# A change to a kernel

A Trainium2 kernel in raw Bass. Each change is traced through the code before it is run; then its result is given, and at the end why.

## The inputs

From the reference program:

~~~python
kernel_name = 'mk_cond_resid_d2_seqx_r4_6ac99e'
_drawn_inputs = setup_inputs
def setup_inputs(seed: int=0):
    np.random.seed(seed)
    _w = jnp.asarray
    def _rec_inputs():
        import jax
        import jax.numpy as jnp
        _rk = jax.random.key(seed)
        x = -0.000125 + 0.9999 * jax.random.normal(jax.random.fold_in(_rk, 1), (16, 256, 256), jnp.float32)
        _lenS = 256 - jax.random.randint(jax.random.fold_in(_rk, 7), (16,), 0, max(1, 256 // 4) + 1, jnp.int32)
        _lenS2 = 256 - jax.random.randint(jax.random.fold_in(_rk, 8), (16,), 0, max(1, 256 // 4) + 1, jnp.int32)
        cond_1024 = jax.random.uniform(jax.random.fold_in(_rk, 11), (16, 256), jnp.float32, 0.0, 0.999927)
        return (x, cond_1024)
    x, cond_1024 = _rec_inputs()
    def _L0_cond_setup():
        import jax, jax.numpy as jnp
        import numpy as np
        DT = 0.001
        key = jax.random.key(seed)
        k1, k2 = jax.random.split(key)
        inputs = jax.random.normal(k1, (16, 512, 256), dtype=jnp.float32)
        initial_state = jax.random.uniform(k2, (16, 256), dtype=jnp.float32)
        return {'inputs': inputs, 'initial_state': initial_state}
    _L0_cond_all = _L0_cond_setup()
    _L0_cond_in = {k: v for k, v in _L0_cond_all.items() if k in ()}
    del _L0_cond_all
    def _L1_cond_setup():
        import jax, jax.numpy as jnp
        import numpy as np
        D, HS, HE, E, K = (256, 512, 256, 8, 2)
        B, T = (4, 256)
        N_SHARED = 1
        key = jax.random.key(seed)
        ks = jax.random.split(key, 9)
        g = lambda k, shape, s: jax.random.normal(k, shape, jnp.float32) * s
        return {'x': g(ks[0], (B, T, D), 1.0), 't_emb': g(ks[1], (B, D), 1.0), 'router_W': g(ks[2], (2 * D, E), 0.01), 'router_bias': jnp.zeros((E,), jnp.float32), 'w1': g(ks[3], (D, HS), 0.02), 'w3': g(ks[4], (D, HS), 0.02), 'w2': g(ks[5], (HS, D), 0.02), 'W1e': g(ks[6], (E, D, HE), 0.02), 'W2e': g(ks[7], (E, HE, D), 0.02)}
    _L1_cond_all = _L1_cond_setup()
    _L1_cond_in = {k: v for k, v in _L1_cond_all.items() if k in ('router_W', 'router_bias', 'w1', 'w3', 'w2', 'W1e', 'W2e')}
    del _L1_cond_all
    return {'x': x, 'cond_1024': cond_1024, 'L1_cond_router_W': _L1_cond_in['router_W'], 'L1_cond_router_bias': _L1_cond_in['router_bias'], 'L1_cond_w1': _L1_cond_in['w1'], 'L1_cond_w3': _L1_cond_in['w3'], 'L1_cond_w2': _L1_cond_in['w2'], 'L1_cond_W1e': _L1_cond_in['W1e'], 'L1_cond_W2e': _L1_cond_in['W2e']}
def setup_inputs(seed=0):
    import zlib
    import numpy as np
    out = dict(_drawn_inputs(seed))
    spreads = {'L1_cond_router_bias': (0.0, 0.646)}
    factors = {'L1_cond_router_W': 5.024, 'L1_cond_W1e': 4.891, 'L1_cond_W2e': 4.037}
    for name, (base, spread) in spreads.items():
        noise = np.random.default_rng([zlib.crc32(name.encode()), seed]).standard_normal(out[name].shape)
        drawn = base * np.exp(spread * noise) if base else spread * noise
        out[name] = jnp.asarray(drawn.astype(out[name].dtype))
    for name, factor in factors.items():
        out[name] = (out[name] * factor).astype(out[name].dtype)
    return out
~~~

## The kernel

This version passes the check below. Parts that the changes do not touch are left out, as marked.

~~~python
import concourse.bass as bass
from concourse import mybir
from contextlib import ExitStack
P = 128
T = 256
GT = 512
CHUNK = 1024
HALF = CHUNK // 2
STAGE_END = (8, 24, 40, 72)
def build_spiking_moe(nc, x_t, cond_t, router_w, router_b, w_all, out, x_slots, y_rows):
    F32 = mybir.dt.float32
    F32R = mybir.dt.float32r
# ... lines 13 to 16 left out
    CC, _, N = x_t.shape
    C = CC * P
    NB = cond_t.shape[2]
    E = router_b.shape[0]
    NG = N // GT
    NS = NG // 2
    BG = GT // T
    TT = GT // P
    NT = N // P
    ROUTES = NG // 2
    RT = NT // ROUTES
# ... lines 28 to 35 left out
    STAGES = len(STAGE_END)
    PADS = 15
    XR = 4
    UNITS = NT // 2
# ... lines 40 to 51 stand in the diff
    for n, end in enumerate(STAGE_END[:-1]):
        assert end * P <= 2 * (n + 1) * RT * P - E * (P - 1) + P - 1
    ctx = ExitStack()
    with ctx:
        def sb(name, shape, dt=F32):
            return ctx.enter_context(nc.sbuf_tensor(name, shape, dt))
        def sem(name):
            return ctx.enter_context(nc.semaphore(name))
# ... lines 60 to 66 stand in the diff
        x1k = [sb(f"x1_{n}", [P, CC, GT]) for n in range(4)]
        front = sb("front", [P, 3, CC, W])
        x_hi = sb("x_hi", [P, CC, GT], F32R)
        x_lo = sb("x_lo", [P, CC, GT], F32R)
        parts = sb("parts", [P, 8, GT], F32R)
        works = sb("works", [P, 2 + SB, GT])
# ... lines 73 to 85 stand in the diff
        zeros = sb("zeros", [P, C])
        nowhere = sb("nowhere", [P, 2 * E, 2])
        logit = sb("logit", [P, RT, E])
        score = sb("score", [P, NT, E])
# ... lines 90 to 94 left out
        first = sb("first", [P, RT])
# ... lines 96 to 102 left out
        token = sb("token", [P, NT])
# ... lines 104 to 111 left out
        row_e = sb("row_e", [P, E + 1])
        row_d = sb("row_d", [P, E])
# ... lines 114 to 119 stand in the diff
        row_i = sb("row_i", [1, 2 * STEPS], I32)
        pad_i = sb("pad_i", [P, E], I32)
        chosen = sb("chosen", [P, 2, NT])
        denom = sb("denom", [P, NT])
        denom_e = sb("denom_e", [P, NT])
        recip = sb("recip", [P, NT])
# ... lines 126 to 148 left out
        hot_g = [past, past_d]
        yv = [w_raw_e[:, n, 0:CHUNK].rearrange("p (q c) -> p q c", q=4) for n in range(2)]
        yv += [front_flat[:, n * 4 * C:(n + 1) * 4 * C].rearrange("p (q c) -> p q c", q=4) for n in range(YR - 2)]
        ps = [ctx.enter_context(nc.psum_tensor(f"ps{n}", [P, GT], F32)) for n in range(4)]
        ps_d = [ctx.enter_context(nc.psum_tensor(f"ps_d{n}", [P, GT], F32)) for n in range(2)]
# ... lines 154 to 165 stand in the diff
        s_crw = sem("cond_rw_made")
        s_cl = sem("cond_logit_summed")
        s_clc = sem("cond_logit_kept")
# ... lines 169 to 174 left out
        s_spike = sem("spikes_made")
        s_x1 = sem("x1_made")
# ... lines 177 to 183 stand in the diff
        s_xev = sem("x1_rows_copied")
        s_route = sem("route_step")
        s_prefix = sem("prefixes_made")
        s_ranks = sem("ranks_summed")
        s_taken = sem("ranks_taken")
# ... lines 189 to 192 left out
        s_scat = [sem(f"x1_rows_scattered{n}") for n in range(ROUTES)]
# ... lines 194 to 200 left out
        s_base = sem("base_made")
        s_xg = [sem(f"tiles_loaded{n}") for n in range(XR)]
# ... lines 203 to 216 left out
        s_out = sem("out_stored")
        UNIT_AT = (0, 1, 2, 3, 4, 5, 6, 7, 8, 9, 10, 11, 14, 15, 12, 13)
        CONSTS, GATE_STEPS = 21, 12
        def after(engine, semaphore, value):
            if value > 0:
                engine.wait_ge(semaphore, value)
        def rows_at(g):
            return TT * (g % NS)
        def home_of(g):
            return TT * (NS + g) if g < NS else TT * (g - NS)
        def stage_of(s):
            return sum(2 * s >= end for end in STAGE_END)
        def hid_of(g, b):
            return first_hid[:, b, :] if g == NS and b < 2 else hid[:, b, :]
        block = ctx.enter_context(nc.Block())
        @block.sync
        def _(sp):
            def load_x(g, c):
                n = g % 4
# ... lines 236 to 243 stand in the diff
            row_of = {}
            def load_rows(s):
# ... lines 246 to 251 left out
            def clear_pads(a):
                sp.wait_ge(s_list, STAGES)
                sp.wait_ge(s_const, CONSTS)
                _, loaded = nc.values_load_multi_w_load_instructions(
                    pad_i[0:1, a:a + 2], engines=[mybir.EngineType.SP], min_val=0, max_val=DUMMY - P)
                for n in range(2):
                    sp.dma_start(x_slots[bass.ds(loaded[n], P), 0:C], zeros[:, :]).then_inc(s_pad, 16)
                    sp.dma_start(x_slots[bass.ds(loaded[n], P), C:CW], nowhere[:, a + n, :]).then_inc(s_pad, 16)
            def load_tiles(s):
                n = stage_of(s)
                if s == 0 or stage_of(s - 1) < n:
                    sp.wait_ge(s_list, n + 1)
                    sp.wait_ge(s_scat[n], 16 * 2 * RT)
# ... lines 265 to 267 left out
                if s < XR:
                    sp.wait_ge(s_wneg, NCHUNK)
# ... lines 270 to 273 left out
                for u in range(2):
                    sp.dma_start(xg[:, s % XR, u, :], x_slots[bass.ds(row_of[2 * s + u], P), :]
                                 ).then_inc(s_xg[s % XR], 16)
            def load_y(n):
                u = UNIT_AT[n]
                after(sp, s_comb, n - YR + 1)
                if n == YR - 1:
                    sp.wait_ge(s_down, NS * SB + 2)
                sp.dma_start(yv[n % YR].rearrange("p (t k) c -> p t k c", t=2),
                             y_rows[bass.ds(u * 4 * P, 4 * P), :].rearrange("(t p k) c -> p t k c", t=2, p=P)
                             ).then_inc(s_yv[n % YR], 16)
            def store_out(n):
                u = UNIT_AT[n]
                sp.wait_ge(s_comb, n + 1)
                if u // 2 == NG - 1:
# ... lines 289 to 298 stand in the diff
            sp.dma_start(rw[:, :, :], router_w).then_inc(s_small, 16)
            sp.dma_start(rb[:, :], router_b.partition_broadcast(P)).then_inc(s_small, 16)
            for c in range(CC):
                load_x(1, c)
            sp.wait_ge(s_wplo, 16)
            sp.dma_start(w_down[:, :], w_all[:, NCHUNK * CHUNK:(NCHUNK + 1) * CHUNK]).then_inc(s_wdown, 16)
            for c in range(CC):
                load_x(2, c)
            sp.wait_ge(s_wlo[1], 16)
            for c in range(CC):
                load_x(3, c)
            sp.wait_ge(s_const, CONSTS)
            dummy = x_slots[bass.ds(DUMMY, E * P), :].rearrange("(t p) c -> p t c", p=P)
            sp.dma_start(dummy[:, :, 0:C], zeros[:, :].unsqueeze(1).to_broadcast([P, E, C])).then_inc(s_dummy, 16)
            sp.dma_start(dummy[:, :, C:CW], nowhere[:, E:2 * E, :]).then_inc(s_dummy, 16)
# ... lines 314 to 337 left out
        def _(pool):
# ... lines 339 to 342 left out
            def add_w(k):
                cols = slice(k * CHUNK, (k + 1) * CHUNK)
                pool.wait_ge(s_wneg, k + 1)
                nc.gpsimd.dma_start(w_lo[:, cols], w_all[:, cols], accum_op=ALU.add).then_inc(s_wlo[k], 16)
            def add_half(first, sem_made, sem_lo):
                cols = slice(first, first + HALF)
                pool.wait_ge(sem_made, 1)
                nc.gpsimd.dma_start(w_lo[:, cols], w_all[:, cols], accum_op=ALU.add).then_inc(sem_lo, 16)
# ... lines 351 to 360 left out
            def scatter(r, first=0, end=RT):
                pool.wait_ge(s_slot, r + 1)
                for t in range(first, end):
                    g = (r * RT + t) // TT
                    if r < 2:
# ... lines 366 to 376 stand in the diff
                for u in range(2):
                    nc.gpsimd.indirect_dma_start(
                        y_rows, bass.IndirectOffsetOnAxis(ap=y_row[:, 2 * s + u:2 * s + u + 1], axis=0),
                        y_sb[s % YB][:, u * C:(u + 1) * C], None).then_inc(s_yst[s % YB], 16)
            nc.gpsimd.memset(mask[:, :], 1.0).then_inc(s_const, 1)
            nc.gpsimd.memset(by_batch(rates[0])[:, :, 0:1], 0.0).then_inc(s_const, 1)
# ... lines 383 to 389 stand in the diff
            nc.gpsimd.memset(nowhere[:, :, :], 0.0).then_inc(s_const, 1)
            nc.gpsimd.memset(member[0][:, :, 0:1], 0.0).then_inc(s_const, 1)
            nc.gpsimd.memset(done_t[:, :], 0.0).then_inc(s_const, 1)
# ... lines 393 to 401 stand in the diff
            nc.gpsimd.iota(back_e[:, :], pattern=[[-1, E]], base=E, channel_multiplier=0,
                           allow_small_or_imprecise_dtypes=True).then_inc(s_const, 1)
# ... lines 404 to 410 stand in the diff
            nc.gpsimd.memset(same_e[:, :, 0:1], 0.0).then_inc(s_const, 1)
            add_half(0, s_wpneg, s_wplo)
# ... lines 413 to 442 left out
        def _(act_e):
# ... lines 444 to 456 left out
            def split_w(k):
                act_e.wait_ge(s_w[k], 16)
# ... lines 459 to 461 left out
                nc.scalar.activation(w_lo[:, cols], raw, ACT.Copy, scale=-1.0).then_inc(s_wneg, 1)
            def split_half(first, sem_raw, sem_made):
                act_e.wait_ge(sem_raw, 16)
                cols = slice(first, first + HALF)
                nc.scalar.activation(w_hi[:, cols], w_raw_s[:, 0, cols], ACT.Copy)
                nc.scalar.activation(w_lo[:, cols], w_raw_s[:, 0, cols], ACT.Copy, scale=-1.0).then_inc(sem_made, 1)
            def split(g):
                act_e.wait_ge(s_x1, g + 1)
                after(act_e, s_up, g * SB)
                after(act_e, s_xlo, g)
                nc.scalar.activation(x_hi[:, :, :], x1k[g % 4][:, :, :], ACT.Copy).then_inc(s_xhi, 1)
            def split_first():
                act_e.wait_ge(s_x1, 1)
                for c in range(CC):
# ... lines 476 to 487 stand in the diff
            def silu(g, b):
                act_e.wait_ge(s_up, g * SB + b + 1)
                after(act_e, s_hid, g * SB + b - 1)
                nc.scalar.activation(act[:, b % 2, :], ps[2 * (b % 2)][:, :], ACT.Silu).then_inc(s_act, 1)
            def cond_kept():
                act_e.wait_ge(s_cl, 1)
                nc.scalar.activation(cond_logit[:, :, :].rearrange("p b e -> p (b e)"), ps_r[:, PS_COND:GT],
                                     ACT.Copy).then_inc(s_clc, 1)
# ... lines 496 to 503 stand in the diff
                    elif at == 2:
                        split_w(2)
                    elif at == 3:
                        round_up(2, 0)
                    elif at == 4:
                        round_up(2, 1)
                    elif at == 5:
                        make_rates(3, 0)
                        make_rates(3, 1)
# ... lines 513 to 538 stand in the diff
                    elif at == 2:
                        split_w(6)
                    elif at == 3:
                        make_rates(5, 0)
# ... lines 543 to 570 stand in the diff
                        silu(g, b)
                    if g < NS:
                        beside(g, 2 * b)
                    if g < NS:
# ... lines 575 to 577 left out
            def experts_beside(s):
# ... lines 579 to 598 stand in the diff
                for s in range(STEPS + 3):
                    if s < STEPS:
                        act_e.wait_ge(s_ext, s + 1)
                        after(act_e, s_eup, s - 1)
                        nc.scalar.activation(xt_hi[s % 2].rearrange("p c s -> p (c s)"), ps_x[s % 2][:, :],
                                             ACT.Copy).then_inc(s_exhi, 1)
                    if 1 <= s <= STEPS:
                        act_e.wait_ge(s_eup, s)
                        after(act_e, s_eht, s - 2)
                        nc.scalar.activation(gelu[:, (s - 1) % 2, :], ps[1][:, :], ACT.Gelu).then_inc(s_ege, 1)
                    if 2 <= s <= STEPS + 1:
                        act_e.wait_ge(s_eht, s - 1)
                        after(act_e, s_edn, s - 3)
                        nc.scalar.activation(ht_hi[s % 2].rearrange("p c s -> p (c s)"), ps_h[s % 2][:, :],
                                             ACT.Copy).then_inc(s_ehhi, 1)
                    if 3 <= s:
                        act_e.wait_ge(s_edn, s - 2)
                        after(act_e, s_yst[(s - 3) % YB], 32 * ((s - 3) // YB))
                        if s - 3 == SB:
                            act_e.wait_ge(s_x1, NG)
                        nc.scalar.activation(y_sb[(s - 3) % YB], ps[3][:, :], ACT.Copy).then_inc(s_ey, 1)
# ... lines 620 to 643 left out
        def _(dve):
            route_n = [0]
            gate_n = [0]
            def step_done(ins):
                route_n[0] += 1
                ins.then_inc(s_route, 1)
            def step_before():
                dve.wait_ge(s_route, route_n[0])
# ... lines 652 to 665 left out
            def spike(g):
                dve.wait_ge(s_floor, g + 1)
                rows = front[:, 2, :, :].rearrange("p c (b t) -> p (c b) t", b=BG).bitcast(I32)
                nc.vector.tensor_tensor(all_spikes, rows[:, :, 1:T + 1], rows[:, :, 0:T],
                                        ALU.subtract).then_inc(s_spike, 1)
            def new_x1(g):
                dve.wait_ge(s_spike, g + 1)
                x1 = x1k[g % 4][:, :, :].rearrange("p c (b t) -> p (c b) t", b=BG)
                nc.vector.scalar_tensor_tensor(x1, all_spikes, PER_SPIKE, x1, ALU.mult, ALU.add).then_inc(s_x1, 1)
# ... lines 675 to 682 left out
            def front_x1(g):
# ... lines 684 to 686 left out
                yield 1.22
# ... lines 688 to 699 stand in the diff
            def one_hot(r, k, scores_in):
                step_before()
                step_done(nc.vector.tensor_reduce(best[:, :], scores_in[:, :, :], axis=AX.X, op=ALU.max))
                yield 0.2
                step_before()
# ... lines 705 to 719 left out
            def choose(r):
                tiles = slice(r * RT, (r + 1) * RT)
                dve.wait_ge(s_score, r + 1)
                step_done(nc.vector.tensor_tensor(sel[:, :, :], score[:, tiles, :],
                                                  rb[:, :].unsqueeze(1).to_broadcast([P, RT, E]), ALU.add))
                yield 0.2
                yield from one_hot(r, 0, sel)
                step_before()
# ... lines 728 to 736 stand in the diff
                                                         ALU.mult, ALU.add))
                yield 0.2
                yield from one_hot(r, 1, sel_2)
                step_before()
                step_done(nc.vector.tensor_tensor(member[r % 2][:, :, 1:RT + 1],
# ... lines 742 to 746 left out
                nc.vector.tensor_tensor_scan(prefix[:, :, :].rearrange("p e t -> p (e t)"),
                                             same_e[:, :, :].rearrange("p e t -> p (e t)"),
                                             member[r % 2][:, :, :].rearrange("p e t -> p (e t)"), 0.0,
                                             ALU.mult, ALU.add).then_inc(s_prefix, 1)
                yield 0.25
            def place(r):
                tiles = slice(r * RT, (r + 1) * RT)
                dve.wait_ge(s_ranks, r + 1)
                nc.vector.tensor_tensor(slot_e[:, :, :], ps_r[:, PS_RANK:PS_TOTAL].rearrange("p (e t) -> p e t", e=E),
                                        first_e[:, 0:E].unsqueeze(2).to_broadcast([P, E, RT]),
                                        ALU.add).then_inc(s_taken, 1)
# ... lines 758 to 778 left out
            def tile_list(n):
                last = n == STAGES - 1
# ... lines 781 to 879 left out
            def split_first():
                for c in range(CC):
# ... lines 882 to 885 left out
                    nc.vector.tensor_tensor(x_lo[:, c, :], x1k[0][:, c, :], x_hi[:, c, :].bitcast(F32),
# ... lines 887 to 893 stand in the diff
                    dve.wait_ge(s_scat[g // 2], 16 * 2 * RT)
# ... lines 895 to 902 stand in the diff
                u = UNIT_AT[n]
                par, seen, at = n % YR, n // YR + 1, home_of(u // 2) + 2 * (u % 2)
                if u // 2 < NG - 1:
                    dve.wait_ge(s_base, 2 * (u // 2 + 1))
                else:
                    dve.wait_ge(s_scat[u // 4], 16 * 2 * RT)
                dve.wait_ge(s_gate, GATE_STEPS)
                dve.wait_ge(s_yv[par], 16 * seen)
                for k in range(2):
# ... lines 912 to 918 stand in the diff
                    last.then_inc(s_cmid if k == 0 else s_comb, 1)
# ... lines 920 to 1053 left out
            for g in range(NS, NG):
                if g > NS:
                    finish(g - 1)
                shared(g, fill_late)
# ... lines 1058 to 1063 stand in the diff
                return nc.tensor.matmul(out, x_hi, w_lo, start=False, stop=stop, skip_group_check=True)
            def w_ready(k):
                pe.wait_ge(s_wneg, k + 1)
                pe.wait_ge(s_wlo[k], 16)
            def up(g, b, halves=(0, 1)):
                after(pe, s_hid, g * SB + b - 1)
                for half in halves:
                    for c in range(CC):
                        col = UP_S + ((b * 2 + half) * CC + c) * P
                        wh, wl = w_hi[:, col:col + P], w_lo[:, col:col + P]
                        last = three(ps[2 * (b % 2) + half][:, :], wh, wl, x_hi[:, c, :], x_lo[:, c, :],
                                     c == 0, c == CC - 1)
                if 1 in halves:
                    last.then_inc(s_up, 1)
            def down(g, b):
                pe.wait_ge(s_hid, g * SB + b + 1)
                if b == 0:
                    after(pe, s_base, 2 * g)
                for t in range(TT):
                    last = nc.tensor.matmul(ps_d[t // 2][:, (t % 2) * C:(t % 2 + 1) * C], hid_of(g, b)[:, t * P:(t + 1) * P],
# ... lines 1084 to 1126 stand in the diff
                    pe.wait_ge(s_part, 2)
                    pe.wait_ge(s_wpneg, 1)
                    pe.wait_ge(s_wplo, 16)
                if g != NS:
# ... lines 1131 to 1142 stand in the diff
                down(g, 0)
# ... lines 1144 to 1181 stand in the diff
                    pe.wait_ge(s_list, stage_of(s) + 1)
                _, loaded = nc.values_load_multi_w_load_instructions(
# ... lines 1184 to 1188 left out
            def products(bank, hi, lo, s, first):
                for u in range(2):
                    e = weights_of[2 * s + u]
                    for c in range(CC):
                        col = e + (EXP + first + c * C)
                        last = three(bank[:, u * C:(u + 1) * C], hi[:, c, u * P:(u + 1) * P],
                                     lo[:, c, u * P:(u + 1) * P], w_hi[:, bass.ds(col, C)],
                                     w_lo[:, bass.ds(col, C)], c == 0, c == CC - 1)
                return last
            def to_channels(s):
                pe.wait_ge(s_xg[s % XR], 32 * (s // XR + 1))
                after(pe, s_exlo, s - 1)
# ... lines 1201 to 1226 stand in the diff
                pe.wait_ge(s_hid, NS * SB)
                for s in range(STEPS + 3):
                    if s % 2 == 0 and s < STEPS:
                        load_experts(s)
                    if s == 1:
                        pe.wait_ge(s_base, 2 * NS)
                    if s < STEPS:
                        to_channels(s)
                    if 1 <= s <= STEPS:
# ... lines 1236 to 1241 stand in the diff
                        for u in range(2):
# ... lines 1243 to 1249 stand in the diff
                        pe.wait_ge(s_ege, STEPS)
                        up(NS, 0, (0,))
                    if 3 <= s:
                        pe.wait_ge(s_ehlo, s - 2)
                        after(pe, s_ey, s - 3)
                        products(ps[3], ht_hi[(s - 3) % 2], ht_lo[(s - 3) % 2], s - 3, CC * C).then_inc(s_edn, 1)
# ... lines 1256 to 1258 left out
            pe.wait_ge(s_const, CONSTS)
# ... lines 1260 to 1266 left out
def kernel(**inputs):
# ... lines 1268 to 1272 left out
    B, seq, C = x.shape
    CC = C // P
    N = B * seq
    w1, w3, w2 = f["L1_cond_w1"], f["L1_cond_w3"], f["L1_cond_w2"]
    w1e, w2e = f["L1_cond_W1e"], f["L1_cond_W2e"]
    E = w1e.shape[0]
# ... lines 1279 to 1306 left out
~~~

## The check

Each version is built for the chip and then run in the instruction-level simulator with its race detector on. The run must end, and the outputs must be finite and agree with the reference within bounds. A version can fail by a data race, a semaphore race, a deadlock, NaN or inf, wrong values, a read of memory that it has not written, or a refusal by the build. The simulator fills memory that was never written with NaN and refuses most reads of bytes that still belong to an earlier tile.

## Change 1, to the kernel above

~~~diff
--- before.py
+++ after.py
@@ -40,12 +40,14 @@
     YR = 5
     YB = 10
     CW = C + 2
+    RW = C + 2 * E
+    LW = P + E
     DT = 0.001
     PER_SPIKE = 999.99993896484375
     THIRD = 1.0 / 3.0
     W = BG * (T + 1)
     LONGEST = max(b - a for a, b in zip((0,) + STAGE_END, STAGE_END))
-    PS_RANK = 2 * RT * E
+    PS_RANK = RW
     PS_TOTAL = PS_RANK + RT * E
     PS_COND = GT - NB * E
     assert STAGE_END[-1] * P >= 2 * N + E * (P - 1) and NG == 8 and ROUTES == STAGES
@@ -60,7 +62,7 @@
         w_hi = sb("w_hi", [P, NCHUNK * CHUNK], F32R)
         w_lo = sb("w_lo", [P, NCHUNK * CHUNK], F32R)
         w_down = sb("w_down", [P, CHUNK])
-        base = sb("base", [P, NT, CW])
+        base = sb("base", [P, NT, RW])
         w_raw_s = base[:, NT - 4 * SHARED_CHUNKS:NT, :].rearrange("p (k t) c -> p k (t c)", k=SHARED_CHUNKS)
         xg = sb("xg", [P, XR, 2, CW])
         w_raw_e = xg[:, :, :, :].rearrange("p (k r) u c -> p k (r u c)", k=2)
@@ -73,13 +75,13 @@
         rw = sb("rw", [P, 2 * CC, E])
         rb = sb("rb", [P, E])
         cond = sb("cond", [P, CC, NB])
-        cond_rw = sb("cond_rw", [P, CC, NB, E])
         cond_logit = sb("cond_logit", [P, NB, E])
         mask = sb("mask", [P, W])
-        ident = sb("ident", [P, P])
+        mix = sb("mix", [P, LW + E])
+        ident = mix[:, E:LW]
         earlier = sb("earlier", [P, P])
-        count = sb("count", [P, P])
-        count_p = sb("count_p", [P, P])
+        count = sb("count", [P, LONGEST])
+        count_p = sb("count_p", [P, LONGEST])
         first_e = sb("first_e", [P, E + 1])
         back_e = sb("back_e", [P, E])
         same_e = sb("same_e", [P, E, RT + 1])
@@ -114,6 +116,7 @@
         taken = sb("taken", [P, E])
         past = sb("past", [P, LONGEST, E])
         past_d = sb("past_d", [P, LONGEST, E])
+        cond_rw = past[:, 0:CC * NB, :].rearrange("p (c b) e -> p c b e", c=CC)
         past_n = sb("past_n", [P, LONGEST])
         past_r = sb("past_r", [P, LONGEST])
         exp_i = sb("exp_i", [1, 2 * STEPS], I32)
@@ -154,12 +157,14 @@
         ps_x, ps_h = [ps[0], ps_d[0]], [ps[2], ps_d[1]]
         ps_r = ctx.enter_context(nc.psum_tensor("ps_r", [P, GT], F32))
         ps_t = ctx.enter_context(nc.psum_tensor("ps_t", [P, GT], F32))
+        ps_row = [ps_t, ps_r]
         s_w = [sem(f"w_loaded{n}") for n in range(NCHUNK)]
         s_wneg = sem("minus_w_hi_made")
         s_wlo = [sem(f"w_lo_made{n}") for n in range(NCHUNK)]
         s_wpart = sem("w_first_half_loaded")
         s_wpneg = sem("minus_w_hi_first_half_made")
         s_wplo = sem("w_lo_first_half_made")
+        s_mix = sem("mix_loaded")
         s_small = sem("small_loaded")
         s_cond = sem("cond_loaded")
         s_const = sem("const_made")
@@ -177,7 +182,6 @@
         s_part = sem("first_x_parts_made")
         s_xhi = sem("x_hi_made")
         s_xlo = sem("x_lo_made")
-        s_logit = sem("logits_summed")
         s_lsum = sem("logits_kept")
         s_score = sem("scores_made")
         s_xt = sem("x1_transposed")
@@ -236,8 +240,7 @@
                 if g >= 4:
                     sp.wait_ge(s_xhi, g - 3)
                     sp.wait_ge(s_xlo, g - 3)
-                    sp.wait_ge(s_logit, g - 3)
-                    sp.wait_ge(s_xt, 2 * (g - 3))
+                    sp.wait_ge(s_xt, TT * (g - 3))
                 sp.dma_start(x1k[n][:, c, :], x_t[c, :, bass.ds(g * GT, GT)]).then_inc(s_x[n][c], 16)
             def load_w(k):
                 sp.dma_start(w_raw_s[:, k, 0:CHUNK], w_all[:, k * CHUNK:(k + 1) * CHUNK]).then_inc(s_w[k], 16)
@@ -289,10 +292,12 @@
                     sp.wait_ge(s_base, u + 1)
                 at = home_of(u // 2) + 2 * (u % 2)
                 sp.dma_start(out[bass.ds(u * 2 * P, 2 * P), :].rearrange("(t p) c -> p t c", p=P),
-                             base[:, bass.ds(at, 2), 0:C]).then_inc(s_out, 16)
+                             base[:, bass.ds(at, 2), E:E + C]).then_inc(s_out, 16)
             load_x(0, 0)
             sp.dma_start(cond[:, :, :], cond_t).then_inc(s_cond, 16)
             load_x(0, 1)
+            sp.dma_start(mix[:, 0:E], router_w[:, 0, :]).then_inc(s_mix, 16)
+            sp.dma_start(mix[:, LW:LW + E], router_w[:, 1, :]).then_inc(s_mix, 16)
             sp.dma_start(w_raw_s[:, 0, 0:HALF], w_all[:, 0:HALF]).then_inc(s_wpart, 16)
             sp.dma_start(w_raw_s[:, 0, HALF:CHUNK], w_all[:, HALF:CHUNK]).then_inc(s_w[0], 16)
             load_w(1)
@@ -366,11 +371,11 @@
                         shared_step(1 + r + (t + 4) // 8, (t + 4) % 8)
                     else:
                         expert_step((3 if r == 2 else 10) + t // 2, t % 2 == 1)
-                    pool.wait_ge(s_xev, 2 * g + 1 + t % TT // 2)
+                    pool.wait_ge(s_xev, TT * g + t % TT + 1)
                     for k in range(2):
                         nc.gpsimd.indirect_dma_start(
                             x_slots, bass.IndirectOffsetOnAxis(ap=slot_i[:, k, r * RT + t:r * RT + t + 1], axis=0),
-                            base[:, rows_at(g) + t % TT, :], None).then_inc(s_scat[r], 16)
+                            base[:, rows_at(g) + t % TT, E:E + CW], None).then_inc(s_scat[r], 16)
             def scatter_y(s):
                 pool.wait_ge(s_ey, s + 1)
                 pool.wait_ge(s_yrow, 2 * (s + 1))
@@ -383,7 +388,7 @@
             nc.gpsimd.memset(by_batch(rates[1])[:, :, 0:1], 0.0).then_inc(s_const, 1)
             pool.wait_ge(s_const, 1)
             nc.gpsimd.memset(by_batch(mask[:, :])[:, :, 0:1], 0.0).then_inc(s_const, 1)
-            nc.gpsimd.memset(ident[:, :], 0.0).then_inc(s_const, 1)
+            nc.gpsimd.memset(ident, 0.0).then_inc(s_const, 1)
             nc.gpsimd.memset(earlier[:, :], 1.0).then_inc(s_const, 1)
             nc.gpsimd.memset(same_e[:, :, :], 1.0).then_inc(s_const, 1)
             nc.gpsimd.memset(zeros[:, :], 0.0).then_inc(s_const, 1)
@@ -393,9 +398,9 @@
             nc.gpsimd.memset(left[:, :], 0.0).then_inc(s_const, 1)
             nc.gpsimd.iota(token[:, :], pattern=[[2 * P, NT]], base=0, channel_multiplier=2,
                            allow_small_or_imprecise_dtypes=True).then_inc(s_const, 1)
-            nc.gpsimd.iota(count[:, :], pattern=[[1, P]], base=0, channel_multiplier=0,
+            nc.gpsimd.iota(count[:, :], pattern=[[1, LONGEST]], base=0, channel_multiplier=0,
                            allow_small_or_imprecise_dtypes=True).then_inc(s_const, 1)
-            nc.gpsimd.iota(count_p[:, :], pattern=[[P, P]], base=0, channel_multiplier=0,
+            nc.gpsimd.iota(count_p[:, :], pattern=[[P, LONGEST]], base=0, channel_multiplier=0,
                            allow_small_or_imprecise_dtypes=True).then_inc(s_const, 1)
             nc.gpsimd.iota(first_e[:, :], pattern=[[SPACE, E + 1]], base=0, channel_multiplier=0,
                            allow_small_or_imprecise_dtypes=True).then_inc(s_const, 1)
@@ -404,7 +409,7 @@
             pool.wait_ge(s_const, 17)
             nc.gpsimd.iota(nowhere[:, :, 0], pattern=[[P, 2 * E]], base=2 * N, channel_multiplier=1,
                            allow_small_or_imprecise_dtypes=True).then_inc(s_const, 1)
-            nc.gpsimd.affine_select(out=ident[:, :], in_=ident[:, :], compare_op=ALU.not_equal, fill=1.0,
+            nc.gpsimd.affine_select(out=ident, in_=ident, compare_op=ALU.not_equal, fill=1.0,
                                     base=0, pattern=[[-1, P]], channel_multiplier=1).then_inc(s_const, 1)
             nc.gpsimd.affine_select(out=earlier[:, :], in_=earlier[:, :], compare_op=ALU.is_gt, fill=0.0,
                                     base=0, pattern=[[1, P]], channel_multiplier=-1).then_inc(s_const, 1)
@@ -476,12 +481,14 @@
                     nc.scalar.activation(x_hi[:, c, :], x1k[0][:, c, :], ACT.Copy).then_inc(
                         s_xhi if c == CC - 1 else s_part, 1)
             def copy_rows(g, r):
-                act_e.wait_ge(s_xt, 2 * g + r + 1)
-                if g >= NS:
-                    act_e.wait_ge(s_scat[(g - NS) // 2], 16 * 2 * RT)
-                    act_e.wait_ge(s_base, 2 * (g - NS + 1))
-                nc.scalar.activation(base[:, bass.ds(rows_at(g) + 2 * r, 2), 0:C],
-                                     ps_t[:, :].rearrange("p (t c) -> p t c", t=2), ACT.Copy).then_inc(s_xev, 1)
+                for t in range(2):
+                    n = TT * g + 2 * r + t
+                    act_e.wait_ge(s_xt, n + 1)
+                    if g >= NS:
+                        act_e.wait_ge(s_scat[(g - NS) // 2], 16 * 2 * RT)
+                        act_e.wait_ge(s_base, 2 * (g - NS + 1))
+                    nc.scalar.activation(base[:, rows_at(g) + 2 * r + t, :], ps_row[t][:, 0:RW],
+                                         ACT.Copy).then_inc(s_xev, 1)
             def scores(r):
                 act_e.wait_ge(s_lsum, r + 1)
                 nc.scalar.activation(score[:, r * RT:(r + 1) * RT, :], logit[:, :, :], ACT.Sigmoid).then_inc(s_score, 1)
@@ -496,8 +503,8 @@
             def beside(g, at):
                 if g == 0:
                     if at == 0:
+                        cond_kept()
                         copy_rows(0, 1)
-                        cond_kept()
                     elif at == 1:
                         make_rates(2, 0)
                         make_rates(2, 1)
@@ -513,26 +520,30 @@
                     elif at == 7:
                         split(1)
                         copy_rows(1, 0)
+                        copy_rows(1, 1)
                         scores(0)
                         split_w(3)
-                        copy_rows(1, 1)
                 elif g == 1:
                     if at == 0:
                         round_up(3, 0)
                     elif at == 1:
                         round_up(3, 1)
+                    elif at == 2:
+                        copy_rows(2, 0)
                     elif at == 3:
                         split_w(4)
                     elif at == 5:
                         make_rates(4, 0)
                         make_rates(4, 1)
+                    elif at == 6:
+                        copy_rows(2, 1)
                     elif at == 7:
                         split(2)
+                        copy_rows(3, 0)
                         round_up(4, 0)
                         round_up(4, 1)
-                        copy_rows(2, 0)
+                        copy_rows(3, 1)
                         split_w(5)
-                        copy_rows(2, 1)
                 elif g == 2:
                     if at == 0:
                         scores(1)
@@ -543,28 +554,28 @@
                         make_rates(5, 1)
                     elif at == 5:
                         split_w(7)
-                    elif at == 6:
-                        copy_rows(3, 0)
                     elif at == 7:
                         split(3)
                         round_up(5, 0)
                         round_up(5, 1)
-                        copy_rows(3, 1)
                         split_w(8)
                 elif g == 3:
-                    if at == 2:
+                    if at == 0:
+                        copy_rows(4, 0)
+                    elif at == 2:
+                        copy_rows(4, 1)
                         split_w(9)
                     elif at == 4:
                         make_rates(6, 0)
                         make_rates(6, 1)
                     elif at == 5:
-                        copy_rows(4, 0)
+                        copy_rows(5, 0)
                     elif at == 6:
                         round_up(6, 0)
+                        copy_rows(5, 1)
                     elif at == 7:
                         scores(2)
                         round_up(6, 1)
-                        copy_rows(4, 1)
             def shared(g):
                 for b in range(SB):
                     if (g, b) != (NS, 0):
@@ -579,20 +590,17 @@
                 if s == 0:
                     make_rates(7, 0)
                     make_rates(7, 1)
-                    copy_rows(5, 0)
-                elif s == 1:
-                    copy_rows(5, 1)
                 elif s == 3:
                     round_up(7, 0)
                     round_up(7, 1)
                     copy_rows(6, 0)
+                elif s == 4:
+                    copy_rows(6, 1)
                 elif s == 5:
-                    copy_rows(6, 1)
+                    copy_rows(7, 0)
                 elif s == 6:
+                    copy_rows(7, 1)
                     scores(3)
-                    copy_rows(7, 0)
-                elif s == 8:
-                    copy_rows(7, 1)
                 elif s == 24:
                     split(NS)
             def experts():
@@ -688,12 +696,16 @@
                 new_x1(g)
                 yield 1.22
             def keep_logits(r):
+                rows = slice(rows_at(2 * r), rows_at(2 * r) + RT)
                 dve.wait_ge(s_clc, 1)
-                dve.wait_ge(s_logit, 2 * (r + 1))
+                dve.wait_ge(s_xev, 2 * TT * (r + 1))
                 after(dve, s_score, r)
+                step_done(nc.vector.tensor_tensor(logit[:, :, :], base[:, rows, 0:E], base[:, rows, E + C:RW], ALU.add))
+                yield 0.2
+                step_before()
                 nc.vector.tensor_tensor(
                     logit[:, :, :].rearrange("p (b t) e -> p b t e", t=T // P),
-                    ps_r[:, r % 2 * RT * E:(r % 2 + 1) * RT * E].rearrange("p (b t e) -> p b t e", t=T // P, e=E),
+                    logit[:, :, :].rearrange("p (b t) e -> p b t e", t=T // P),
                     cond_logit[:, r * RB:(r + 1) * RB, :].unsqueeze(2).to_broadcast([P, RB, T // P, E]),
                     ALU.add).then_inc(s_lsum, 1)
                 yield 0.2
@@ -728,9 +740,9 @@
                 if r >= 2:
                     dve.wait_ge(s_scat[r - 2], 16 * 2 * RT)
                 rows = slice(rows_at(2 * r), rows_at(2 * r) + RT)
-                step_done(nc.vector.tensor_copy(base[:, rows, C + 1], first[:, :]))
-                yield 0.2
-                step_done(nc.vector.tensor_copy(base[:, rows, C], token[:, tiles]))
+                step_done(nc.vector.tensor_copy(base[:, rows, E + C + 1], first[:, :]))
+                yield 0.2
+                step_done(nc.vector.tensor_copy(base[:, rows, E + C], token[:, tiles]))
                 yield 0.2
                 step_before()
                 step_done(nc.vector.scalar_tensor_tensor(sel_2[:, :, :], hot[:, 0, tiles, :], -1.0e30, sel[:, :, :],
@@ -887,7 +899,7 @@
                                             ALU.subtract).then_inc(s_xlo if c == CC - 1 else s_part, 1)
             def finish(g):
                 dve.wait_ge(s_down, (g + 1) * SB)
-                dve.wait_ge(s_xev, 2 * (g + 1))
+                dve.wait_ge(s_xev, TT * (g + 1))
                 if g < NS:
                     dve.wait_ge(s_wneg, SHARED_CHUNKS)
                 else:
@@ -895,8 +907,8 @@
                 if g == NG - 1:
                     dve.wait_ge(s_comb, UNIT_AT.index(UNITS - 1) + 1)
                 for d in range(2):
-                    rows = base[:, bass.ds(rows_at(g) + 2 * d, 2), 0:C]
-                    home = base[:, bass.ds(home_of(g) + 2 * d, 2), 0:C]
+                    rows = base[:, bass.ds(rows_at(g) + 2 * d, 2), E:E + C]
+                    home = base[:, bass.ds(home_of(g) + 2 * d, 2), E:E + C]
                     nc.vector.scalar_tensor_tensor(home, ps_d[d][:, :].rearrange("p (t c) -> p t c", t=2), THIRD, rows,
                                                    ALU.mult, ALU.add).then_inc(s_base, 1)
             def unit(n):
@@ -912,7 +924,7 @@
                     if k == 1:
                         dve.wait_ge(s_cmid, n + 1)
                     for t in range(2):
-                        tile = base[:, at + t, 0:C]
+                        tile = base[:, at + t, E:E + C]
                         last = nc.vector.scalar_tensor_tensor(tile, yv[par][:, 2 * t + k, :],
                                                               gate[:, k, 2 * u + t:2 * u + t + 1], tile,
                                                               ALU.mult, ALU.add)
@@ -1058,6 +1070,7 @@
             finish(NG - 1)
         @block.tensor
         def _(pe):
+            sums_n, rows_n = [0], [0]
             def three(out, x_hi, x_lo, w_hi, w_lo, start, stop):
                 nc.tensor.matmul(out, x_hi, w_hi, start=start, stop=False, skip_group_check=True)
                 nc.tensor.matmul(out, x_lo, w_hi, start=False, stop=False, skip_group_check=True)
@@ -1084,43 +1097,40 @@
                                             w_down[:, b * C:(b + 1) * C], start=b == 0 and t % 2 == 0,
                                             stop=b == SB - 1, skip_group_check=True)
                 last.then_inc(s_down, 1)
-            def sums_taken(g):
-                return 2 * (g // 2)
-            def logits(g):
-                pe.wait_ge(s_x1, g + 1)
-                after(pe, s_lsum, g // 2)
-                after(pe, s_taken, sums_taken(g))
-                at = g // 2 % 2 * RT * E + g % 2 * TT * E
-                for t in range(TT):
-                    for c in range(CC):
-                        last = nc.tensor.matmul(ps_r[:, at + t * E:at + (t + 1) * E], x1k[g % 4][:, c, t * P:(t + 1) * P],
-                                                rw[:, c, :], start=(c == 0), stop=(c == CC - 1))
-                last.then_inc(s_logit, 1)
             def to_rows(g, r):
                 pe.wait_ge(s_x1, g + 1)
-                after(pe, s_xev, 2 * g + r)
+                pe.wait_ge(s_mix, 32)
                 for t in range(2):
-                    for c in range(CC):
-                        n = (2 * r + t) * P
-                        last = nc.tensor.transpose(ps_t[:, t * C + c * P:t * C + (c + 1) * P], x1k[g % 4][:, c, n:n + P],
-                                                   ident[:, :])
-                last.then_inc(s_xt, 1)
+                    n = TT * g + 2 * r + t
+                    after(pe, s_xev, n - 1)
+                    if t == 1:
+                        after(pe, s_clc, min(sums_n[0], 1))
+                        after(pe, s_taken, 2 * (sums_n[0] - 1))
+                    toks = slice((2 * r + t) * P, (2 * r + t + 1) * P)
+                    nc.tensor.matmul(ps_row[t][:, 0:LW], x1k[g % 4][:, 0, toks], mix[:, 0:LW], start=True, stop=True)
+                    nc.tensor.matmul(ps_row[t][:, LW:RW], x1k[g % 4][:, 1, toks], mix[:, E:LW + E],
+                                     start=True, stop=True).then_inc(s_xt, 1)
+                    rows_n[0] = n + 1
             def ranks(r):
                 pe.wait_ge(s_prefix, r + 1)
+                pe.wait_ge(s_xev, rows_n[0])
+                pe.wait_ge(s_clc, 1)
                 after(pe, s_taken, 2 * r)
                 dst = ps_r[:, PS_RANK:PS_TOTAL].rearrange("p (e t) -> p e t", e=E)
                 nc.tensor.matmul(dst, earlier[:, :], member[r % 2][:, :, 1:RT + 1], start=True, stop=False)
                 nc.tensor.matmul(dst, mask[:, 1:P + 1], prefix[:, :, 0:RT], start=False, stop=True)
                 nc.tensor.matmul(ps_r[:, PS_TOTAL:PS_TOTAL + E], mask[:, 1:P + 1], prefix[:, :, RT],
                                  start=True, stop=True).then_inc(s_ranks, 1)
+                sums_n[0] = r + 2
             def cond_products():
                 pe.wait_ge(s_crw, CC)
+                pe.wait_ge(s_xev, 2)
                 for c in range(CC):
                     last = nc.tensor.matmul(ps_r[:, PS_COND:GT], mask[:, 1:P + 1],
                                             cond_rw[:, c, :, :].rearrange("p b e -> p (b e)"),
                                             start=(c == 0), stop=(c == CC - 1))
                 last.then_inc(s_cl, 1)
-                pe.wait_ge(s_clc, 1)
+                sums_n[0] = 1
             def shared(g):
                 pe.wait_ge(s_xlo, g + 1)
                 if g == 0:
@@ -1131,12 +1141,17 @@
                     up(g, 0)
                 if g == 0:
                     w_ready(0)
+                elif g == 3:
+                    to_rows(4, 0)
                 up(g, 1)
                 if g == 0:
+                    cond_products()
                     to_rows(0, 1)
-                    cond_products()
-                    logits(0)
                     w_ready(1)
+                elif g == 1:
+                    to_rows(2, 0)
+                elif g == 3:
+                    to_rows(4, 1)
                 up(g, 2)
                 if g == 0:
                     pe.wait_ge(s_wdown, 16)
@@ -1144,38 +1159,28 @@
                 if g == 1:
                     ranks(0)
                 elif g == 3:
-                    to_rows(4, 0)
+                    to_rows(5, 0)
                 if g == 2:
                     up(2, 3, (0,))
                     ranks(1)
                     up(2, 3, (1,))
                 else:
                     up(g, 3)
-                if g == 2:
-                    to_rows(3, 0)
-                elif g == 3:
-                    logits(5)
-                down(g, 1)
-                if g == 1:
-                    logits(2)
-                elif g == 2:
-                    to_rows(3, 1)
-                elif g == 3:
-                    to_rows(4, 1)
-                down(g, 2)
                 if g == 0:
-                    logits(1)
                     to_rows(1, 0)
                 elif g == 1:
-                    to_rows(2, 0)
-                elif g == 2:
-                    logits(4)
-                down(g, 3)
+                    to_rows(2, 1)
+                elif g == 3:
+                    to_rows(5, 1)
+                down(g, 1)
                 if g == 0:
                     to_rows(1, 1)
-                elif g == 1:
-                    to_rows(2, 1)
-                    logits(3)
+                down(g, 2)
+                if g == 1:
+                    to_rows(3, 0)
+                down(g, 3)
+                if g == 1:
+                    to_rows(3, 1)
             weights_of = {}
             def load_experts(s):
                 if s == 0 or stage_of(s - 1) < stage_of(s):
@@ -1201,26 +1206,19 @@
                 for u in range(2):
                     for c in range(CC):
                         last = nc.tensor.transpose(ps_x[s % 2][:, c * 2 * P + u * P:c * 2 * P + (u + 1) * P],
-                                                   xg[:, s % XR, u, c * P:(c + 1) * P], ident[:, :])
+                                                   xg[:, s % XR, u, c * P:(c + 1) * P], ident)
                 last.then_inc(s_ext, 1)
             def experts_beside(s):
-                if s == 0:
-                    to_rows(5, 0)
-                elif s == 1:
-                    to_rows(5, 1)
+                if s == 1:
                     ranks(2)
                 elif s == 3:
                     to_rows(6, 0)
                 elif s == 4:
-                    logits(6)
+                    to_rows(6, 1)
                 elif s == 5:
-                    logits(7)
-                    to_rows(6, 1)
-                elif s == 6:
                     to_rows(7, 0)
                 elif s == 8:
                     ranks(3)
-                    to_rows(7, 1)
             def experts():
                 for k in range(SHARED_CHUNKS, NCHUNK):
                     w_ready(k)
@@ -1236,6 +1234,8 @@
                         pe.wait_ge(s_exlo, s)
                         after(pe, s_ege, s - 1)
                         products(ps[1], xt_hi[(s - 1) % 2], xt_lo[(s - 1) % 2], s - 1, 0).then_inc(s_eup, 1)
+                    if s == 6:
+                        to_rows(7, 1)
                     if 2 <= s <= STEPS + 1:
                         pe.wait_ge(s_ege, s - 1)
                         after(pe, s_ehlo, s - 3)
@@ -1243,7 +1243,7 @@
                             for m in range(CC):
                                 last = nc.tensor.transpose(ps_h[s % 2][:, m * 2 * P + u * P:m * 2 * P + (u + 1) * P],
                                                            gelu[:, s % 2, u * C + m * P:u * C + (m + 1) * P],
-                                                           ident[:, :])
+                                                           ident)
                         last.then_inc(s_eht, 1)
                     if s == STEPS + 2:
                         pe.wait_ge(s_xlo, NS + 1)
~~~

### Trace

1. The hunks in order.
- Constants: `RW = C + 2 * E` = 272, `LW = P + E` = 136, `PS_RANK = RW` = 272 (was 2·8·8 = 128). RT = NT/ROUTES = 32/4 = 8, so PS_TOTAL = 336, and PS_COND = 512 − 128 = 384.
- `base` rows grow from 258 to 272 columns. `w_raw_s` is viewed over `base`.
- `cond_rw` becomes a view of `past`; `ident` becomes `mix[:, E:LW]`; `count` and `count_p` shrink to LONGEST = 32.
- `ps_row = [ps_t, ps_r]`; `s_mix` is added and `s_logit` removed.
- `load_x` waits on `s_xt` at TT·(g−3). Stores and scatters use columns E onward. Two DMAs load `mix`.
- ACT: `copy_rows` makes two copies, and the schedule moves.
- DVE: `keep_logits` reads `base`; the token columns move to E+C and E+C+1; `finish` and `unit` move to E:E+C.
- PE: `logits` is gone, `to_rows` uses matmuls, `ranks` and `cond_products` get waits, and the schedule moves.

2. Space. N = 4096, NT = 32. `base` adds 32·14·4 = 1792 bytes. `cond_rw` removes 2·16·8·4 = 1024, the two counts remove 2·96·4 = 768, and `mix` adds 16·4 = 64. The net is +64 bytes per partition. The total cannot be formed, since many lines are out. `sb` pads are unknown, but growth is small.

3. Views. `w_raw_s` takes 4 rows per chunk: 4·272 = 1088 ≥ 1024, so `0:CHUNK` fits. `past[:, 0:CC*NB, :]` asks 32 rows. STAGE_END differences are 8, 16, 16, 32, so LONGEST = 32 and the view fits exactly. `count` had 128 entries; its uses lie in omitted `tile_list` lines and should be lengths up to LONGEST, or STEPS. The list works on stage spans, so 32 is plausible; the deciding lines are left out.

4. PSUM bank: does each output fit? ps_row columns 0:272 of 512 fp32 are inside one bank. In `ps_r`, rows use 0:272, ranks 272:336, totals 336:344, cond 384:512, all disjoint.

5. Math of `to_rows`. The first matmul is x chunk 0 transposed times `mix[:, 0:136]` = [router_w0 | ident], so columns 0:8 are logits of chunk 0 and 8:136 are rows 0:128. The second is chunk 1 times `mix[:, 8:144]` = [ident | router_w1], into 136:272: columns 136:264 hold rows 128:256 and 264:272 the logits. `base[E:E+C]` = 8:264 and `base[E+C:RW]` = 264:272 match. The router's rw has 2·CC entries, chunks 0 and 1 for x, as before (`rw[:, c, :]`). fp32 operands match in dtype.

6. Start flags. Both matmuls carry start=True in one bank; the second clears bits of the whole bank, not data, and neither accumulates afterward. `ranks` accumulates: dst start=True, then start=False adds, with no `to_rows` between them on the in-order PE. `cond_products` accumulates two matmuls consecutively. All are safe.

7. ident written by Pool, `mix` edges by DMA: disjoint bytes. PE waits `s_mix` 32 and, at its start, `s_const` CONSTS. The count of const increments is unchanged at 21. The Pool `affine_select` follows `wait_ge(s_const, 17)`, unchanged. The two DMAs sharing `s_mix` are awaited at the full 32.

8. Token columns versus the copies. `copy_rows` now writes all 272 columns, where previously C and C+1 were outside it. Do token writes get overwritten? `choose(r)` writes columns 264 and 265 of rows for r after `s_score` ≥ r+1. That needs `keep_logits(r)`, which waits `s_xev` ≥ 8(r+1), so every copy of both groups precedes it. `keep_logits` reads 264:272 earlier on DVE, and the score wait covers its completion. No overwrite.

9. Is the old content of the row still needed when `copy_rows(g ≥ 4)` arrives? It waits `s_scat[(g-4)//2]` and `s_base` 2(g−3). For g = 4 these are s_scat[0] full and s_base 2, so finish(0) has read rows 0..3. `finish(0)` waits `s_wneg` SHARED_CHUNKS before it writes its home region, rows 16..19. Rows 16 to 31 of `base` are homes for g < 4; `w_raw_s` covers NT−4·SHARED_CHUNKS onward. With UP_S data of 2·4·2·128 = 2048 columns, SHARED_CHUNKS is likely 2. Rows 0..15 are not reached.

10. `finish(g ≥ 4)` home is rows TT·(g−4), the same rows in place. For g = 4 it reads and writes rows 0..3. s_xev ≥ 20 is awaited.

11. ACT order of copies: (0,0) in omitted start lines, (0,1), (1,0), (1,1), (2,0), (2,1), (3,0), (3,1), (4,0), (4,1), (5,0), (5,1), (6,0), (6,1), (7,0), (7,1). PE order: (0,0), (0,1), (1,0), (1,1), (2,0) at g=1 after up 1, (2,1) after up 3, (3,0), (3,1), (4,0), (4,1), (5,0), (5,1), (6,0), (6,1), (7,0), (7,1). The orders agree, so counts increase in step.

12. Bank handover. `after(pe, s_xev, n-1)`: tile n goes to bank n%2, last used by tile n−2, whose copy makes s_xev = n−1. Correct. Then a PE write to one bank beside an ACT read of the other is clean.

13. `ps_r` conflicts. For t == 1, the clc wait is min(sums_n,1), the taken wait 2(sums_n−1). After `cond_products` sums_n = 1: clc ≥ 1, taken ≥ 0. After ranks(0), sums_n = 2: taken ≥ 2. After ranks(r), 2(r+1). `place` gives one taken per r on the shown line and another sits omitted, consistent with 2·r in `ranks`. So no DVE read of ps_r overlaps.
`ranks` waits s_xev ≥ rows_n, all row copies done. `cond_products` waits s_xev 2, so tile 1 is copied. All users of ps_r are covered.

14. Deadlock, group 0. PE: up(0,1), cond_products (needs s_xev 2 from ACT `copy_rows(0,0)` in omitted lines before; the PE tile (0,0) likewise is issued early), then to_rows(0,1): tile 2 needs xev 1; tile 3 needs xev 2 and s_clc 1. ACT in beside(0,0): cond_kept, then copy_rows(0,1). beside(0,0) follows silu(0,0), needing s_up 1. s_cl comes from PE after up(0,1), which needs only s_hid −1. Fine. Copy(0,1) takes tile 2, then 3, both issued. Then beside(0,1) make_rates. up(0,2) needs s_hid 1: DVE after act 1. Silu precedes beside. Fine. cond_rw needs DVE; s_crw precedes.

15. Group 0, end. PE: up 3, to_rows(1,0) needing s_x1 ≥ 2 and tile 4: xev 3, tile 5: xev 4, already given. Then down(0,1), to_rows(1,1): tile 6 needs xev 5, from ACT copy_rows(1,0) in beside(0,7). at 7 is 2b+1 with b = 3, after silu(0,3), needing s_up 4: issued before. ACT `split(1)` first waits s_x1 2, `after(s_up, 4)`, `s_xlo` 1. PE at that point has done up(0,3). Copy(1,0) then proceeds. Copy(1,1): tile 6 issued after down(0,1), which needs s_hid 2. DVE produces hid; the DVE's fillers run from generators, whose waits matter. scores(0) waits s_lsum 1, which now needs s_xev 8 on DVE, given by copy(1,1) just before scores(0). The DVE hid(0,3) needs s_act 4, given earlier. PE down(0,2) does not block tile 6. If DVE reaches keep_logits(0) before producing hid(0,1), PE would stall at up(0,3), and xev 8 would never come. The filler schedule is left out; formerly logits(1) sat after down(0,2), needing hid(0,2), a stronger dependency, so the new one is earlier.

16. Group 1. PE: to_rows(2,0) after up(1,1) needs s_x1 3 and tile 8: xev 7; tile 9: xev 8. ACT copy(1,1) is behind only split(1) and copy(1,0). Needs s_x1 ≥ 3 during group 1: previously logits(2), after down(1,1), needed x1(2). Now x1(2) is needed before up(1,2). DVE makes x1(2) by front_x1(2), which depends on ACT round_up(2,0), (2,1) in beside(0,3), (0,4): earlier. Is it in DVE's program before hid(1,2)? Its placement is in omitted lines. If DVE does front_x1(2) as filler after waiting act(1,2), which needs s_up 7, PE would hang. Old split(2) at beside(1,7) needed it only by the end; old logits(2) preceded down(1,2), after up(1,3). This stays unresolved, though ACT makes the rates for 2 early in group 0.

17. ranks(0) sits before up(1,3): it waits s_prefix 1 and xev 10, from copy_rows(2,0) at beside(1,4)? The key is at == 2 in g 1, b = 1, after silu(1,1), s_up 6, issued. Fine. Prefix(0) needs scores(0), ahead on ACT. DVE must reach choose(0) before hid(1,3), as before. Chain: lsum needed x1 logits; unchanged order.
PE to_rows(2,1): tiles 10, 11 need xev 9, 10, and s_taken 2 from place(0). Does DVE run place(0) before needing later PE work? Old logits(2) also waited `after(pe, s_taken, sums_taken(2))` = 2, placed after down(1,1). Now it precedes down(1,1), after up(1,3). down(1,1) is no dependency of a hid write in group 1. The shift is small.

18. ACT beside(1,6): copy_rows(2,1) after silu(1,3): issued. at 7: split(2), copy(3,0), needing s_x1 4 and PE after down(1,2). x1(3) needs round_up(3,·), at beside(1,0) and (1,1). ACT then does round_up(4) only after copy(3,0). PE to_rows(3,0) waits s_x1 4, formerly logits(3), at group 1's end too, after down 3. Now DVE must make x1(3) with PE before down(1,3) complete. If DVE put finish(1) or work needing s_down 8 before x1(3), it would hang; formerly logits(3) followed down(1,3). finish runs in the next group as in `if g > NS: finish(g - 1)`, so x1(3), a filler of group 1, comes first on that pattern. Round_up(4) waits behind copy(3,0), so DVE's floor for 4 must come later; formerly it stood directly after split(2).

19. Group 3: to_rows(4,0) after up(3,0). scatter(0) in Pool waits s_slot 1 and `shared_step(1 + (t+4)//8, ...)`: for t = 7, shared_step(2, 3), so its last step follows a step of group 2. PE blocks at tile 18: xev 17, in to_rows(4,1) after up(3,1). Pool's last step for r = 0 lies in group 2; no cycle. Copy(5,0) at beside(3,5): s_scat[0] and s_base 4. Fine. x1(4) and x1(5) must exist: round_up(5) is at beside(2,7), before group 3. to_rows(5,0) sits after up(3,2), down(3,0); the old logits(5) followed up(3,3). DVE must make x1(5) before hid(3,2)-dependent work; up(3,3) needs s_hid 14 = hid(3,1), and the ranks(1) taken wait of 4 now stands before up(3,1) in to_rows(4,0) tile 17. Old logits(4), in group 2 after down(2,2), waited sums_taken 4 too. Earlier then, so fine.

20. Group 3 copy(5,1) on beside(3,6) follows PE to_rows(5,1) after up(3,3); silu(3,3) also follows it. Fine. scores(2) at (3,7) needs lsum 3, xev 24: copies through (5,1) done. Good; `keep_logits(2)` had logits(5) before.

21. Base rows 8..15 in experts: copy(6,0) at s = 3 waits s_scat[1] and s_base 6; copy(7,·) s_base 8. PE waits s_base 2·NS at s = 1. Pool's r = 1 steps are shared_step(2..3), finished. PE experts: to_rows(6,0) s=3, (6,1) s=4, (7,0) s=5, (7,1) s=6. Old order had logits(7) at s=5, so x1(7) was already due there. ACT at s = 4 copies (6,1), s = 5 (7,0), s = 6 (7,1), scores(3) at s = 6 after xev 32. PE to_rows(7,1) at s=6 follows products(s_eup) and precedes transposes for s_eht; ACT's beside call place per s is omitted. Tile 30 needs xev 29: copy(7,0) at ACT s=5. ACT s=5 needs s_eht 4 (PE s=5), s_edn 3 (PE s=5). Fine. ranks(2) at s=1 waits xev 24, done. to_rows(6,0) tile 25 waits taken 6, from place(2): formerly logits(6) at s=4 had sums_taken(6) = 6. One step earlier; DVE must run place(2) before a step it cannot reach; ranks(2) stands two steps ahead. DVE order is not printed.

22. `load_x(g≥4)` waits s_xt 4(g−3): g=4 gives 4, group 0's four tiles read. The removed s_logit wait is subsumed by the matmul reads. `load_x(7)` needs s_xt 16, from group 1's end. Fine. ACT and DVE uses are covered by s_xhi and s_xlo.

23. `cond_rw` aliasing `past`: writes to `past` start at tile_list(0), after place(0), after ranks(0), behind s_cl in PE order, and keep_logits waited s_clc. Ordered. `hot_g = [past, past_d]` gate use is later still. DVE `step_before` in keep_logits waits on the first add; s_lsum still follows it. `after(dve, s_score, r)` guards logit.

24. The token copies at 264, 265 precede the scatter through s_slot. The scatter reads 258 columns, 8:266. The logits' residue at 266:272 is unused. `finish` at 8:264 spares them.

25. Weighing. Numbers, banks, layout and semaphore counts all close. The remaining risk is a hang from to_rows(2,0) placed before up(1,2), or (5,0) before up(3,3), against unseen DVE filler order; then `count` width. The riskiest new access is the row write into ps_r, closed by `after(pe, s_xev, n - 1)`, `after(pe, s_clc, min(sums_n[0], 1))` and `after(pe, s_taken, 2 * (sums_n[0] - 1))`. The forecast is a pass.

Verdict before the run: it passes the check (chance of passing: 77 in 100).

### Result

The version passed the check. It also gave the right result on a Trainium2 chip.

## Why change 1 passed

A near version failed with a data race:

~~~text
PsumBankConflict: PSUM bank conflict (core 0): Activation READ(ps_r) and the earlier PE WRITE(ps_r) both use PSUM bank 6, partitions 0-31, and nothing orders them: the earlier instruction is PE instruction #34 and engine Activation is only synchronized with PE instructions through #32.
Prior Instruction I-4033 :  PE Matmult out=[dt.float32@ps_r_set+384:[[512, 128], [1, 128]]] in=[dt.float32@past_set+128:[[256, 128], [1, 128]], dt.float32@mask_set+1:[[514, 128], [1, 128]]] start_tensor_calc=False stop_tensor_calc=True tile_size=(128, 128) tile_position=(0, 0)  update:S[cond_logit_summed]++1
[cut]
~~~

From that version to this one (the hunks that bear on the fault; 3 others are left out):

~~~diff
--- before.py
+++ after.py
@@ -504,6 +504,6 @@
                 if g == 0:
                     if at == 0:
+                        cond_kept()
                         copy_rows(0, 1)
-                        cond_kept()
                     elif at == 1:
                         make_rates(2, 0)
@@ -1071,4 +1071,5 @@
         @block.tensor
         def _(pe):
+            sums_n, rows_n = [0], [0]
             def three(out, x_hi, x_lo, w_hi, w_lo, start, stop):
                 nc.tensor.matmul(out, x_hi, w_hi, start=start, stop=False, skip_group_check=True)
@@ -1103,10 +1104,16 @@
                     n = TT * g + 2 * r + t
                     after(pe, s_xev, n - 1)
+                    if t == 1:
+                        after(pe, s_clc, min(sums_n[0], 1))
+                        after(pe, s_taken, 2 * (sums_n[0] - 1))
                     toks = slice((2 * r + t) * P, (2 * r + t + 1) * P)
                     nc.tensor.matmul(ps_row[t][:, 0:LW], x1k[g % 4][:, 0, toks], mix[:, 0:LW], start=True, stop=True)
                     nc.tensor.matmul(ps_row[t][:, LW:RW], x1k[g % 4][:, 1, toks], mix[:, E:LW + E],
                                      start=True, stop=True).then_inc(s_xt, 1)
+                    rows_n[0] = n + 1
             def ranks(r):
                 pe.wait_ge(s_prefix, r + 1)
+                pe.wait_ge(s_xev, rows_n[0])
+                pe.wait_ge(s_clc, 1)
                 after(pe, s_taken, 2 * r)
                 dst = ps_r[:, PS_RANK:PS_TOTAL].rearrange("p (e t) -> p e t", e=E)
@@ -1115,6 +1122,8 @@
                 nc.tensor.matmul(ps_r[:, PS_TOTAL:PS_TOTAL + E], mask[:, 1:P + 1], prefix[:, :, RT],
                                  start=True, stop=True).then_inc(s_ranks, 1)
+                sums_n[0] = r + 2
             def cond_products():
                 pe.wait_ge(s_crw, CC)
+                pe.wait_ge(s_xev, 2)
                 for c in range(CC):
                     last = nc.tensor.matmul(ps_r[:, PS_COND:GT], mask[:, 1:P + 1],
@@ -1122,5 +1131,5 @@
                                             start=(c == 0), stop=(c == CC - 1))
                 last.then_inc(s_cl, 1)
-                pe.wait_ge(s_clc, 1)
+                sums_n[0] = 1
             def shared(g):
                 pe.wait_ge(s_xlo, g + 1)
@@ -1137,6 +1146,6 @@
                 up(g, 1)
                 if g == 0:
+                    cond_products()
                     to_rows(0, 1)
-                    cond_products()
                     w_ready(1)
                 elif g == 1:
~~~

The weak place is `ps_r`, now shared by odd row tiles, the cond sums and the ranks. Issue order on PE does not wait for ACT's reads.

In the near version PE ran `to_rows(0, 1)` and then `cond_products()`. ACT ran `copy_rows(0, 1)` before `cond_kept()`. The message names PE #34, the cond matmul at `ps_r_set+384`, with ACT synchronized only through #32. Likely #32 is tile 3's last matmul, whose `s_xt` increment releases the copy of `ps_r[:, 0:RW]`. The columns are disjoint, but the bank is the same. The PSUM page says that a different address in the same bank and quadrant still collides.

Here `cond_products` runs first, after `pe.wait_ge(s_xev, 2)`, so tile 1 has been copied. Tile 3 then waits at `after(pe, s_clc, min(sums_n[0], 1))`, and ACT runs `cond_kept()` before `copy_rows(0, 1)` to match. Without that ACT swap, the copy would wait for tile 3 while tile 3 waited for `s_clc` (not run). For later sums, `pe.wait_ge(s_xev, rows_n[0])` and `after(pe, s_taken, 2 * (sums_n[0] - 1))` guard the two directions.

The trace in hindsight. The forecast was right. Step 13 decided it, with step 12's bank handover.

Step 14 is false in "which needs only s_hid −1": `g * SB + b - 1` for `up(0, 1)` is 0, so there is no `s_hid` wait, and `w_ready(0)` stands before it, waiting `s_wneg` 1 and `s_wlo[0]` 16. The conclusion stands.

Steps 15 to 19 and 21 rested on the unprinted DVE filler order, step 3 on the unseen uses of `count`, step 9 on a guessed SHARED_CHUNKS, step 13 on the unseen second `s_taken` increment and step 23 on unseen `tile_list` lines. The pass settles the hang, width and space doubts for this build; the chip run agrees.

To carry over. When row tiles move into a PSUM bank that already holds other sums, check every PE write against every ACT or DVE read of that bank, even at disjoint columns. Then check that the reader's program order matches the new waits.
